# Relational GNN layer with residual norm: the point in each block where a ring segment is cleared, the end of the paired relation sums, and the input check that selects the fast path

A Trainium2 kernel in raw Bass, reviewed for correctness before it was run.

## The reference

~~~python
import numpy as np
import jax
import jax.numpy as jnp
def _softmax(x, axis=-1):
    return jax.nn.softmax(x, axis=axis)
def _gelu(x):
    return jax.nn.gelu(x, approximate=True)
def _silu(x):
    return jax.nn.silu(x)
def _sigmoid(x):
    return jax.nn.sigmoid(x)
def _layernorm(x, axis=-1, eps=1e-05):
    m = jnp.mean(x, axis=axis, keepdims=True)
    v = jnp.var(x, axis=axis, keepdims=True)
    return (x - m) / jnp.sqrt(v + eps)
def _scatter_add(tgt, idx, src, axis=0):
    return tgt.at[idx].add(src)
def _segment_sum(src, seg, n):
    return jax.ops.segment_sum(src, seg, n)
kernel_name = 'mk_gnn_resnorm_d1_gnn_r8_1375a5'
def setup_inputs(seed: int=0):
    np.random.seed(seed)
    _w = jnp.asarray
    def _rec_inputs():
        import jax
        import jax.numpy as jnp
        _gk = jax.random.key(seed)
        x = -0.000202 + 1 * jax.random.normal(jax.random.fold_in(_gk, 1), (6250, 128), jnp.float32)
        _s = jax.random.randint(jax.random.fold_in(_gk, 2), (50000,), 0, 6250, jnp.int32)
        _d = jax.random.randint(jax.random.fold_in(_gk, 3), (50000,), 0, 6250, jnp.int32)
        _loop = jnp.arange(6250, dtype=jnp.int32)
        src = jnp.concatenate([_s, _d, _loop])
        dst = jnp.concatenate([_d, _s, _loop])
        _o = jnp.argsort(dst, stable=True)
        src = src[_o]
        dst = dst[_o]
        edge_type_40 = jax.random.randint(jax.random.fold_in(_gk, 13), (106250,), 0, 40, jnp.int32)
        return (x, src, dst, edge_type_40)
    x, src, dst, edge_type_40 = _rec_inputs()
    def _L0_gnn_setup():
        import jax, jax.numpy as jnp
        import numpy as np
        N, E, D, R = (6250, 200000, 128, 40)
        DIFFUSION_STEPS = 1
        key = jax.random.key(seed)
        ks = jax.random.split(key, 8)
        return {'h': jax.random.normal(ks[0], (N, D), dtype=jnp.float32), 'rFeatures': jax.random.normal(ks[1], (R, D), dtype=jnp.float32), 'relation_weights': jax.random.normal(ks[2], (R, D, D), dtype=jnp.float32) * (1.0 / np.sqrt(D)), 'loop_weight': jax.random.normal(ks[3], (D, D), dtype=jnp.float32) * (1.0 / np.sqrt(D)), 'norm': jax.random.uniform(ks[4], (N, 1), dtype=jnp.float32), 'edge_src': jax.random.randint(ks[5], (E,), 0, N, dtype=jnp.int32), 'edge_dst': jax.random.randint(ks[6], (E,), 0, N, dtype=jnp.int32), 'edge_type': jax.random.randint(ks[7], (E,), 0, R, dtype=jnp.int32)}
    _L0_gnn_all = _L0_gnn_setup()
    _L0_gnn_in = {k: v for k, v in _L0_gnn_all.items() if k in ('rFeatures', 'relation_weights', 'loop_weight')}
    del _L0_gnn_all
    return {'x': x, 'src': src, 'dst': dst, 'edge_type_40': edge_type_40, 'L0_gnn_rFeatures': _L0_gnn_in['rFeatures'], 'L0_gnn_relation_weights': _L0_gnn_in['relation_weights'], 'L0_gnn_loop_weight': _L0_gnn_in['loop_weight']}
def reference(x, src, dst, edge_type_40, L0_gnn_rFeatures, L0_gnn_relation_weights, L0_gnn_loop_weight):
    import jax
    import jax.numpy as jnp
    def _L0_gnn_ref(h, rFeatures, relation_weights, loop_weight, norm, edge_src, edge_dst, edge_type):
        import jax, jax.numpy as jnp
        import numpy as np
        N, E, D, R = (6250, 200000, 128, 40)
        DIFFUSION_STEPS = 1
        n, d = h.shape
        r = relation_weights.shape[0]
        seg = edge_dst.astype(jnp.int32) * r + edge_type.astype(jnp.int32)
        for _ in range(DIFFUSION_STEPS):
            S = jax.ops.segment_sum(h[edge_src], seg, num_segments=n * r).reshape(n, r, d)
            cnt = jax.ops.segment_sum(jnp.ones(edge_src.shape, h.dtype), seg, num_segments=n * r).reshape(n, r)
            agg = jnp.einsum('nrd,rdf->nf', S, relation_weights) + cnt @ rFeatures
            h = agg * norm
        h = jax.nn.relu(h + h @ loop_weight)
        return h
    deg = jnp.maximum(jax.ops.segment_sum(jnp.ones(dst.shape, jnp.float32), dst, num_segments=6250), 1.0)
    deg_isqrt = deg ** (-0.5)
    x = _layernorm(x + _L0_gnn_ref(x, L0_gnn_rFeatures, L0_gnn_relation_weights, L0_gnn_loop_weight, deg_isqrt[:, None], src, dst, edge_type_40), axis=-1)
    return x
_drawn_inputs = setup_inputs
def setup_inputs(seed=0):
    import zlib
    import numpy as np
    out = dict(_drawn_inputs(seed))
    spreads = {}
    factors = {}
    for name, (base, spread) in spreads.items():
        noise = np.random.default_rng([zlib.crc32(name.encode()), seed]).standard_normal(out[name].shape)
        drawn = base * np.exp(spread * noise) if base else spread * noise
        out[name] = jnp.asarray(drawn.astype(out[name].dtype))
    for name, factor in factors.items():
        out[name] = (out[name] * factor).astype(out[name].dtype)
    return out
~~~

## The kernel before

This version failed with a data race:

~~~text
RaceCondition: Single-core race (core 0)
WRITE(ring) without proper synchronization with prior op WRITE(ring) which is DVE instruction #251, but this WRITE is only synchronized with DVE instructions through #239.
Prior Instruction I-23845 : DVE TensorCopy wait:S[sums_done]>=1 out=[dt.float32@ring_set:[[22960, 128], [560, 41], [1, 12]]] in=[dt.float32@zeros_set:[[492, 128], [1, 492]]] 
Current Instruction I-13424 : ACT TensorCopy out=[dt.float32@ring_set:R[Activation_tmp_13429][[22960, 128], [560, 41], [1, 11]]] in=[dt.float32@win_ps1_set+1:[[512, 128], [12, 41], [1, 11]]]  update:S[copied]++1
~~~

Parts that the change does not touch are left out, as marked.

~~~python
from contextlib import ExitStack
import concourse.bass as bass
from concourse import mybir
ALU = mybir.AluOpType
AX = mybir.AxisListType
F32 = mybir.dt.float32
BF16 = mybir.dt.bfloat16
FP16 = mybir.dt.float16
I32 = mybir.dt.int32
F32R = mybir.dt.float32r
P = 128
N, E, D, R = 6250, 106250, 128, 40
EPS = 1e-05
BANK = 512
BLOCK = P
BLOCKS = -(-N // BLOCK)
LAST_ROWS = N - (BLOCKS - 1) * BLOCK
TPB = 17
TILES = BLOCKS * TPB
FULL = E // P
REST = E - FULL * P
assert TILES * P >= E
WIN = 12
COLS = R + 1
SEGS = 4
SEG = BLOCK + WIN
AHEAD = 7
BEHIND = 5
COLS_T = TILES + TPB
POS = 20
POS_LOAD = 4
ROW_LOAD = 16
ROUND_SHIFT = 10
ROUND_MULT = -(-(1 << ROUND_SHIFT) // SEGS)
assert all(b * ROUND_MULT >> ROUND_SHIFT == b // SEGS for b in range(BLOCKS + 1))
HOTS = 8
HALF = 8
HALVES = [range(0, HALF), range(HALF, TPB)]
BANKS = 6
assert AHEAD >= BANKS and HOTS > AHEAD
PAIR = 2
assert HALF % PAIR == 0
SAFE = 6
LAST_SUMS_FROM = 8
LAST_SHARE = 4
FIN_TILE, FIN_LAST_TILES = 3, (10, 13)
FIN_AT, DEG_AT = 8, 16
PAIRED = 44
LN_STEPS = 9
W_LOAD = 5
W_LOADS = R // W_LOAD + 1
CHECKS = 7
CLEARS = range(0, 1), range(1, 2)
USED = -(-E // P)
RAW = 2 * TPB
GROUPS = -(-TPB // 2)
HIGH_AHEAD = 4
LOW_AHEAD = 3
LAST = BLOCKS - 1
FREE_W = 25
PLAIN_BLOCKS = 5
PLAIN = PLAIN_BLOCKS * TPB
BY_ROW = [i * TPB + TPB // 2 for i in (9, 14, 19, 24, 29, 34, 39, 43, 47)] + [-(-E // P) - 1]
BY_ROW_BUFS = 8
X_ROWS = N // P
X_LEFT = N - P * X_ROWS
STAGE = 4
STAGES = X_ROWS // STAGE + 1
assert X_ROWS % STAGE == 0
STAGE_AT = {0: (1, 4, 7, 10, 13, 16), 1: (2, 5, 8, 11, 14)}
STAGED_FIRST = 2
G_NODES = 448
G_CHUNKS = BLOCKS * BLOCK // G_NODES
G_RELS = 4
G_GROUPS = R // G_RELS
G_SETUP = 2
G_STEPS = 3 + R + 3 * G_CHUNKS
assert G_CHUNKS * G_NODES == BLOCKS * BLOCK and G_GROUPS * G_RELS == R
PARTS = 2
assert STAGED_FIRST + sum(len(v) for v in STAGE_AT.values()) == STAGES and PLAIN_BLOCKS >= 4
assert USED > LAST * TPB + LAST_SUMS_FROM and R % W_LOAD == 0 and FREE_W % W_LOAD == 0
def sum_jobs():
    jobs = []
    for c in range(0, PAIRED, 2):
        jobs.append(((c, c + 1), (c + 2) * TPB + SAFE + 1, (c + 3) * TPB + 12))
    jobs.append(((PAIRED,), (PAIRED + 1) * TPB + 13, (PAIRED + 2) * TPB + 9))
    jobs.append(((PAIRED + 1,), (PAIRED + 2) * TPB + 10, (PAIRED + 3) * TPB + 7))
    jobs.append(((PAIRED + 2,), (PAIRED + 3) * TPB + 8, (PAIRED + 4) * TPB + 5))
    jobs.append(((PAIRED + 3,), LAST * TPB + LAST_SUMS_FROM, None))
    return jobs
JOBS = sum_jobs()
JOB_OF = {c: j for j, (blocks, _, _) in enumerate(JOBS) for c in blocks}
assert PAIRED + 3 == LAST - 1
def fin_at(i, k):
    if k == FIN_TILE and i >= 4:
        return i - 4
    if i == LAST and k in FIN_LAST_TILES:
        return LAST - 3 + FIN_LAST_TILES.index(k)
    return None
def bank_users():
    users = []
    for t in range(USED):
        users.append(("tile", t))
        if fin_at(*divmod(t, TPB)) is not None:
            users.append(("fin", fin_at(*divmod(t, TPB))))
    return users + [("fin", LAST - 1)]
USERS = bank_users()
BANK_OF = {user: n % BANKS for n, user in enumerate(USERS)}
LAST_USER = {user: USERS[n - BANKS] for n, user in enumerate(USERS) if n >= BANKS}
def bank_of(t):
    return BANK_OF["tile", t]
def build(nc, x, src_main, src_by_tile, src_rest, dst_main, dst_rest, type_main, type_rest, r_features, relation_w, loop_w, out):
    with ExitStack() as ctx:
        x_parts = nc.dram_tensor("x_parts", [N, PARTS * D], F32, kind="Internal").ap()
        def sb(name, shape, dt):
            return ctx.enter_context(nc.sbuf_tensor(name, shape, dt))
        def psum(name, shape, dt=F32):
            return ctx.enter_context(nc.psum_tensor(name, shape, dt))
        def sem(name):
            return ctx.enter_context(nc.semaphore(name))
        w = sb("w", [P, COLS, D], F32)
        loop = sb("loop", [P, D], F32)
        ident = sb("ident", [P, P], F32)
        ones = sb("ones", [P, P], F32)
        src = sb("src", [P, COLS_T], I32)
        dst_f = sb("dst_f", [P, COLS_T], F32)
        typ_f = sb("typ_f", [P, COLS_T], F32)
        rel_f = sb("rel_f", [P, COLS_T], F32)
        key_f = sb("key_f", [P, COLS_T], F32)
        pos = sb("pos", [1, BLOCKS * POS], I32)
        iota = sb("iota", [P, R * WIN], FP16)
        ring = sb("ring", [P, COLS, SEGS * SEG], F32)
        def pieces(flat):
            at = 0
            while True:
                cols = yield (flat[:, at - cols:at] if at else None)
# ... lines 137 to 143 left out
        dst, typ = (piece(COLS_T).bitcast(I32) for _ in range(2))
        head, head_next, head_seg, head_off, head_gap, blk_i, rounds, pos_2d = (
            piece(POS)[0:BLOCKS].bitcast(I32) for _ in range(8))
        after = piece(TILES)
        iota_i = piece(R * WIN).bitcast(I32)
        zeros = sb("zeros", [P, COLS, WIN], F32)
        worst = sb("worst", [P, CHECKS], F32)
        broken = sb("broken", [P, CHECKS], F32)
        broken_sum = sb("broken_sum", [1, 1], F32)
        general = sb("general", [1, 4], I32)
        piece = pieces_in(ring[:].rearrange("p r n -> p (r n)"))
        g_agg, g_cnt = piece(BLOCKS * BLOCK), piece(BLOCKS * BLOCK)
        g_rows, g_rows_t, g_msg, g_type = (piece(P) for _ in range(4))
        g_hot, g_mask, g_from = piece(G_NODES), piece(R), piece(G_CHUNKS)
# ... lines 158 to 190 left out
        def agg_of(c):
            h = c % 2 if c < PAIRED else 0
            return agg_sb[:, JOB_OF[c] % 2, h * BLOCK:(h + 1) * BLOCK]
        def degree_of(c):
            h = c % 2 if c < PAIRED else 0
            return agg_sb[:, JOB_OF[c] % 2, 2 * BLOCK + h:2 * BLOCK + h + 1]
        free_banks = [b for b in range(BANKS) if b not in (BANK_OF["fin", LAST - 1], BANK_OF["fin", LAST - 2])]
# ... lines 198 to 204 left out
        g_degree = agg_sb[:, 0, 2 * BLOCK:2 * BLOCK + 1]
        broken_ps = banks[2][0:1, 0:CHECKS]
        lo_ps = banks[0:2]
        edges_loaded = sem("edges_loaded")
# ... lines 209 to 249 left out
        merged = sem("merged")
        cleared = sem("cleared")
        sums_done = sem("sums_done")
        agg_ready = sem("agg_ready")
# ... lines 254 to 260 left out
        def at_least(eng, s, v):
            if not isinstance(v, int) or v > 0:
                eng.wait_ge(s, v)
        def known(i, low):
            return not isinstance(i, int) or i >= low
        def known_less(i, high):
            return not isinstance(i, int) or i < high
        def seg_start(eng, block):
# ... lines 269 to 276 left out
        def tiles_of(i):
            return min(TPB, USED - i * TPB) if isinstance(i, int) else TPB
        def gathers_into(k, t):
            return len([n for n in range(k, t + 1, TPB) if n not in BY_ROW])
        def rows_in_tile(t):
            return min(P, E - t * P)
        def group_of(t):
            return t // TPB * GROUPS + t % TPB // 2
# ... lines 285 to 295 left out
        def pair_rows(i, j):
            n = min(2 * j + 2, tiles_of(i)) - 2 * j
            at = slice(2 * j, 2 * j + n)
            if isinstance(i, int):
# ... lines 300 to 303 left out
        def window(eng, regs, i, k):
            if k % POS_LOAD == 0:
                n = min(POS_LOAD, TPB - k)
                at = i * POS + k
                eng.load(regs[k:k + n], pos[0:1, at:at + n] if isinstance(i, int) else pos[0:1, bass.ds(at, n)])
# ... lines 309 to 327 left out
        def g_finish(eng, step):
            step(4, False, False, True)
            with eng.Fori(5, BLOCKS + 2) as i:
                step(i, False, False, True)
            for i in range(BLOCKS + 2, BLOCKS + 4):
                step(i, False, False, True)
        block = ctx.enter_context(nc.Block())
        @block.sync
        def _(sp):
# ... lines 337 to 369 left out
            def in_order():
# ... lines 371 to 379 left out
                for j, t in enumerate(BY_ROW):
# ... lines 381 to 383 left out
                    for p in range(rows_in_tile(t)):
                        if p % ROW_LOAD == 0:
                            n = min(ROW_LOAD, rows_in_tile(t) - p)
                            sp.load(index[0:n], by_row_src[0:1, j % BY_ROW_BUFS, p:p + n])
                        row = sp.snap(index[p % ROW_LOAD], min_val=0, max_val=N - 1)
# ... lines 389 to 449 left out
                for k in range(TPB):
                    pool.wait_ge(gathered[k], 16)
                pool.wait_ge(g_step, G_SETUP)
                pool.wait_ge(g_idx, 16)
                g_gather()
                want, then = (pool.alloc_register(f"g_want{n}") for n in range(2))
                pool.reg_mov(then, 2 * 16)
                with pool.Fori(1, TILES):
                    pool.reg_mov(want, then)
                    pool.wait_ge(g_idx, want)
                    pool.reg_add(then, want, 16)
                    g_gather()
            path(pool, in_order, in_general)
        @block.scalar
        def _(act):
            act.wait_ge(padded, 2)
            for t, skip in ((head, 0), (head_next, 1)):
                whole_blocks, more = divmod(FULL - skip, TPB)
                act.dma_start(t[0:whole_blocks, 0:TPB], dst_main[0, skip:skip + whole_blocks * TPB].rearrange(
                    "(b k) -> b k", k=TPB)).then_inc(heads_loaded, 16)
                act.dma_start(t[whole_blocks:whole_blocks + 1, 0:more], dst_main[
                    0:1, skip + whole_blocks * TPB:FULL]).then_inc(heads_loaded, 16)
                act.dma_start(t[whole_blocks:whole_blocks + 1, more:more + 1], dst_rest[0:1, :]).then_inc(heads_loaded, 16)
            act.wait_ge(zeros_done, 1)
            clear_ring(nc.scalar.copy, CLEARS[1])
            def stage_high_part(n):
                act.wait_ge(stage_loaded[n % 2], (n // 2 + 1) * 16)
                if n >= 2:
                    act.wait_ge(staged[n % 2], n // 2 * 16)
                p, rows_each, _, _ = stage_rows(n)
                nc.scalar.copy(x_out[0:p, n % 2, 0:rows_each, 0], x_in[0:p, n % 2, 0:rows_each]).then_inc(stage_high, 1)
            def high(i, j):
                at, whole = pair_rows(i, j)
                for k in range(at.start, at.stop):
                    act.wait_ge(gathered[k], (i + 1) * 16)
                nc.scalar.copy(rows[:, at, 0], whole).then_inc(high_done, 1)
            regs = [act.alloc_register(f"act_pos{k}") for k in range(TPB)]
            def step(i, tiles, sums, fin):
                if tiles and isinstance(i, int):
                    act.wait_ge(pos_ready, 16)
                for k in range(TPB):
                    if tiles and k < tiles_of(i):
                        t = i * TPB + k
                        if k % 2 == 0:
                            ahead, j = pair_ahead(i, k, HIGH_AHEAD)
                            if isinstance(ahead, int) and ahead < PLAIN_BLOCKS:
                                high(ahead, j)
                        if k == 0:
                            if isinstance(i, int) and i == 0:
                                act.wait_ge(ring_zero, len(CLEARS))
                            if known(i, 2):
                                act.wait_ge(cleared, i - 1)
                        if isinstance(i, int) and k in STAGE_AT.get(i, ()):
                            stage_high_part(stage_of(i, k))
                        start = window(act, regs, i, k)
                        act.wait_ge(tile_done, t + 1)
                        at_least(act, copied, t)
                        nc.scalar.copy(ring[:, :, bass.ds(start + 1, WIN - 1)],
                                       win_ps[bank_of(t)][:, :, 1:WIN]).then_inc(copied, 1)
                    if tiles and fin_at(i, k) is not None:
                        copy_fin(fin_at(i, k), fin_ps(fin_at(i, k)))
                    if tiles:
                        for j, (_, _, end) in enumerate(JOBS):
                            if end == i * TPB + k:
                                copy_sums(j)
                    if fin:
                        c = i - 4
                        if k == 5:
                            act.wait_ge(ln, c * LN_STEPS + 1)
                            nc.scalar.sqrt(deg_root[:], deg[:]).then_inc(rooted, 1)
                        if k == 10 and known_less(i, BLOCKS + 3):
                            act.wait_ge(ln, c * LN_STEPS + 4)
                            nxt = x[(c + 1) * P:min((c + 2) * P, N), :] if isinstance(c, int) else x[
                                bass.ds((c + 1) * P, P), :]
                            act.dma_start(x_blk[0:nxt.shape[0], :], nxt).then_inc(x_blk_loaded, 16)
                        if k == 12:
                            act.wait_ge(ln, c * LN_STEPS + 7)
                            nc.scalar.sqrt(var_root[:], var_eps[:]).then_inc(rooted, 1)
                        if k == 16:
                            act.wait_ge(ln, (c + 1) * LN_STEPS)
                            to = out[c * P:min((c + 1) * P, N), :] if isinstance(c, int) else out[bass.ds(c * P, P), :]
                            act.dma_start(to, out_sb[0:to.shape[0], :]).then_inc(stored, 16)
            def copy_sums(j):
                blocks, _, _ = JOBS[j]
                act.wait_ge(sums_done, j + 1)
                if j >= 2:
                    act.wait_ge(fin_done, JOBS[j - 2][0][-1] + 1)
                    act.wait_ge(ln, JOBS[j - 2][0][-1] * LN_STEPS + 1)
                if len(blocks) == 2:
                    nc.scalar.copy(agg_sb[:, j % 2], agg_ps[j % 2][:, 0:2 * BLOCK + 2]).then_inc(agg_ready, 1)
                else:
                    nc.scalar.copy(agg_sb[:, j % 2, 2 * BLOCK:2 * BLOCK + 1], degrees_of(j, 0))
                    nc.scalar.copy(agg_sb[:, j % 2, 0:BLOCK], sums_of(j)).then_inc(agg_ready, 1)
            def copy_fin(c, ps):
                act.wait_ge(fin_done, c + 1)
                at_least(act, ln, (c - 1) * LN_STEPS + 3)
                nc.scalar.copy(fin_sb[:], ps).then_inc(fin_copied, 1)
            def g_turn(t):
                act.wait_ge(g_turned, t + 1)
                nc.scalar.copy(g_rows_t, g_turn_ps).then_inc(g_copied, 1)
            def g_finish_step(i, tiles, sums, fin):
                c = i - 4
# ... lines 552 to 564 left out
            def next_x(c):
                n = min(P, N - (c + 1) * P)
                act.wait_ge(ln, c * LN_STEPS + 4)
                act.dma_start(x_blk[0:n, :], x[(c + 1) * P:(c + 1) * P + n, :]).then_inc(x_blk_loaded, 16)
            def root_and_store(c):
                n = min(P, N - c * P)
                act.wait_ge(ln, c * LN_STEPS + 7)
                nc.scalar.sqrt(var_root[:], var_eps[:]).then_inc(rooted, 1)
# ... lines 573 to 591 left out
            def in_order():
                for n in range(STAGED_FIRST):
                    stage_high_part(n)
                for j in range(HIGH_AHEAD):
                    high(0, j)
                run(act, step)
                drain()
            path(act, in_order, in_general)
            act.wait_ge(stored, BLOCKS * 16)
        @block.vector
        def _(dve):
            done = [0]
            def chain(ins):
                done[0] += 1
                ins.then_inc(meta, 1)
                dve.wait_ge(meta, done[0])
            nc.vector.memset(zeros[:], 0.0).then_inc(zeros_done, 1)
            nc.vector.memset(hot_type[:, :, R:], 0.0).then_inc(types_padded, 1)
            dve.wait_ge(iota_done, 1)
            nc.vector.tensor_copy(iota[:], iota_i)
            dve.wait_ge(zeros_done, 1)
            clear_ring(nc.vector.tensor_copy, CLEARS[0])
            dve.wait_ge(edges_loaded, 4 * 16)
            nc.vector.tensor_copy(typ_f[:], typ)
            chain(nc.vector.tensor_copy(dst_f[:], dst))
            dve.wait_ge(lo_spread, 1)
            half = COLS_T // 2
            for b in range(2):
                c = slice(b * half, (b + 1) * half)
                ins = nc.vector.tensor_tensor(rel_f[:, c], dst_f[:, c], lo_ps[b][:, 0:half], ALU.subtract)
            chain(ins)
            chain(nc.vector.scalar_tensor_tensor(out=key_f[:], in0=typ_f[:], scalar=float(WIN), in1=rel_f[:],
                                                 op0=ALU.mult, op1=ALU.add))
            first = half - 1
            nc.vector.tensor_tensor(after[:, 0:first], dst_f[:, 0:first], lo_ps[0][:, 1:half], ALU.subtract)
            chain(nc.vector.tensor_tensor(after[:, first:TILES], dst_f[:, first:TILES],
                                          lo_ps[1][:, 0:TILES - first], ALU.subtract))
            chain(nc.vector.memset(worst[:], 0.0))
            nc.vector.tensor_reduce(worst[:, 0:1], rel_f[:, 0:TILES], AX.X, ALU.min)
            nc.vector.tensor_reduce(worst[:, 1:2], after, AX.X, ALU.max)
            dve.wait_ge(heads_loaded, 6 * 16)
            tiles = slice(0, TPB)
            nc.vector.tensor_scalar(head_seg[:, tiles], head[:, tiles], 7, None, ALU.arith_shift_right)
            nc.vector.tensor_scalar(head_off[:, tiles], head[:, tiles], BLOCK - 1, None, ALU.bitwise_and)
            chain(nc.vector.tensor_tensor(head_gap[:, tiles], head_next[:, tiles], head[:, tiles], ALU.subtract))
            nc.vector.tensor_reduce(worst[0:BLOCKS, 2:3], head_gap[:, tiles], AX.X, ALU.max)
            nc.vector.tensor_copy(worst[0:1, 3:4], head[0:1, 0:1])
            chain(nc.vector.tensor_tensor(rounds[:, tiles], head_seg[:, tiles], blk_i[:, tiles], ALU.subtract))
            nc.vector.tensor_reduce(worst[0:BLOCKS, 4:5], rounds[:, tiles], AX.X, ALU.max)
            nc.vector.tensor_reduce(worst[0:BLOCKS, 5:6], rounds[:, tiles], AX.X, ALU.min)
            chain(nc.vector.tensor_reduce(worst[0:BLOCKS, 6:7], rounds[:, SAFE:TPB], AX.X, ALU.min))
            for n, (op, limit) in enumerate(((ALU.is_lt, 0), (ALU.is_gt, 0), (ALU.is_gt, WIN - 1), (ALU.is_gt, WIN - 1),
                                             (ALU.is_gt, 1), (ALU.is_lt, -1), (ALU.is_lt, 0))):
                ins = nc.vector.tensor_scalar(broken[:, n:n + 1], worst[:, n:n + 1], float(limit), None, op)
            ins.then_inc(broken_done, 1)
            dve.wait_ge(broken_summed, 1)
            chain(nc.vector.reduce_sum(broken_sum[:], broken_ps, AX.X))
            nc.vector.tensor_copy(general[0:1, 0:1], broken_sum[:]).then_inc(path_known, 1)
            nc.vector.scalar_tensor_tensor(out=head_off[:, tiles], in0=head_seg[:, tiles], scalar=float(SEG),
                                           in1=head_off[:, tiles], op0=ALU.mult, op1=ALU.add)
            chain(nc.vector.tensor_scalar(rounds[:, tiles], head_seg[:, tiles], float(ROUND_MULT), None, ALU.mult))
            chain(nc.vector.tensor_scalar(rounds[:, tiles], rounds[:, tiles], ROUND_SHIFT, None, ALU.arith_shift_right))
            nc.vector.scalar_tensor_tensor(out=pos_2d[:, tiles], in0=rounds[:, tiles], scalar=-float(SEGS * SEG),
                                           in1=head_off[:, tiles], op0=ALU.mult, op1=ALU.add).then_inc(pos_done, 1)
            dve.wait_ge(const_done, 2)
            dve.wait_ge(loop_loaded, 16)
            nc.vector.tensor_tensor(loop[:], loop[:], ident[:], ALU.add).then_inc(loop_done, 1)
            regs = [dve.alloc_register(f"dve_pos{k}") for k in range(TPB)]
            def stage_low_part(n):
                dve.wait_ge(stage_high, n + 1)
                p, rows_each, _, _ = stage_rows(n)
                high_part, low_part = (x_out[0:p, n % 2, 0:rows_each, part] for part in range(PARTS))
                nc.vector.tensor_tensor(low_part, x_in[0:p, n % 2, 0:rows_each], high_part.bitcast(F32),
                                        ALU.subtract).then_inc(stage_low, 1)
            def low(i, j):
                at, whole = pair_rows(i, j)
                dve.wait_ge(high_done, i * GROUPS + j + 1)
                nc.vector.tensor_tensor(rows[:, at, 1], whole, rows[:, at, 0].bitcast(F32), ALU.subtract).then_inc(low_done, 1)
            def one_hot(t, buffer):
                nc.vector.tensor_scalar(hot[:, buffer], iota[:], key_f[:, column(t)], None, ALU.is_equal).then_inc(
                    hot_ready, 1)
            def one_hot_types(i, h):
                ks, t = HALVES[h], i * TPB + HALVES[h][0]
                n = len(ks)
                ts = slice(t, t + n) if isinstance(t, int) else bass.ds(t, n)
                at = slice(ks[0], ks[0] + n)
                nc.vector.tensor_tensor(
                    hot_node[:, at], iota[:, 0:WIN].unsqueeze(1).to_broadcast([P, n, WIN]),
                    rel_f[:, ts].unsqueeze(2).to_broadcast([P, n, WIN]), ALU.is_equal)
                nc.vector.tensor_tensor(
                    hot_type[:, at, 0:R], iota[:, 0:R].unsqueeze(1).to_broadcast([P, n, R]),
                    typ_f[:, ts].unsqueeze(2).to_broadcast([P, n, R]), ALU.is_equal).then_inc(types_ready, 1)
            def finish(c, k, degree, ps=fin_sb, n=P):
                if k == 4:
                    if ps is fin_sb:
                        dve.wait_ge(fin_copied, c + 1)
                    else:
                        dve.wait_ge(last_counted, 1)
                    nc.vector.tensor_scalar(deg[0:n], degree[0:n], 1.0, None, ALU.max).then_inc(ln, 1)
                if k == 6:
                    dve.wait_ge(rooted, 2 * c + 1)
                    nc.vector.reciprocal(norm[:], deg_root[:]).then_inc(ln, 1)
                if k == 7:
                    dve.wait_ge(ln, c * LN_STEPS + 2)
                    if ps is not fin_sb:
                        dve.wait_ge(fin_done, c + 1)
                    nc.vector.tensor_scalar(h_sb[0:n], ps[0:n, 0:D], norm[0:n], 0.0, ALU.mult, ALU.max).then_inc(ln, 1)
                if k == 8:
                    dve.wait_ge(ln, c * LN_STEPS + 3)
                    dve.wait_ge(x_blk_loaded, (c + 1) * 16)
                    nc.vector.tensor_tensor(y_sb[:], h_sb[:], x_blk[:], ALU.add).then_inc(ln, 1)
                if k == 9:
                    dve.wait_ge(ln, c * LN_STEPS + 4)
                    nc.vector.reduce_sum(y_sum[:], y_sb[:], AX.X).then_inc(ln, 1)
                if k == 10:
                    dve.wait_ge(ln, c * LN_STEPS + 5)
                    nc.vector.tensor_scalar(y_mid[:], y_sb[:], float(D), y_sum[:], ALU.mult, ALU.subtract).then_inc(ln, 1)
                if k == 11:
                    dve.wait_ge(ln, c * LN_STEPS + 6)
                    nc.vector.tensor_tensor_reduce(out=h_sb[:], in0=y_mid[:], in1=y_mid[:], scale=1.0 / D ** 3, scalar=EPS,
                                                   op0=ALU.mult, op1=ALU.add, accum_out=var_eps[:]).then_inc(ln, 1)
                if k == 13:
                    dve.wait_ge(rooted, 2 * c + 2)
                    nc.vector.reciprocal(rstd[:], var_root[:]).then_inc(ln, 1)
                if k == 14:
                    dve.wait_ge(ln, c * LN_STEPS + 8)
                    at_least(dve, stored, c * 16)
                    nc.vector.tensor_scalar(out_sb[:], y_mid[:], rstd[:], 1.0 / D, ALU.mult, ALU.mult).then_inc(ln, 1)
            def merge(i, tiles):
                dve.wait_ge(added, i * TPB + SAFE if tiles else USED)
                if not tiles:
                    dve.wait_ge(copied, USED)
                head, tail = seg_start(dve, i - 1), seg_start(dve, i - 2)
                nc.vector.tensor_tensor(
                    ring[:, :, bass.ds(head, WIN)], ring[:, :, bass.ds(head, WIN)],
                    ring[:, :, bass.ds(tail + BLOCK, WIN)], ALU.add).then_inc(merged, 1)
            def clear(i):
                if known(i, 3):
                    dve.wait_ge(merged, i - 1)
                    dve.wait_ge(sums_done, JOB_OF[i - 3] + 1)
                old = seg_start(dve, i - 3 if known(i, 3) else i + 2)
                nc.vector.tensor_copy(ring[:, :, bass.ds(old, WIN)], zeros[:])
                nc.vector.tensor_copy(ring[:, :, bass.ds(old + BLOCK, WIN)], zeros[:]).then_inc(cleared, 1)
            def step(i, tiles, sums, fin):
                c = i - 4
                for k in range(TPB):
                    if sums and known(i, 2) and k == SAFE:
                        merge(i, tiles)
                    if tiles and k < tiles_of(i):
                        t = i * TPB + k
                        if k % 2 == 0:
                            ahead, j = pair_ahead(i, k, LOW_AHEAD)
                            if isinstance(ahead, int) and ahead < PLAIN_BLOCKS:
                                low(ahead, j)
                        if k == 4:
                            one_hot_types(i, 1)
                        if k == 14 and known_less(i, LAST) and i != 2:
                            clear(i)
                        if k == 13 and known_less(i, LAST):
                            one_hot_types(i + 1, 0)
                        if isinstance(i, int) and k in STAGE_AT.get(i, ()):
                            stage_low_part(stage_of(i, k))
                        start = window(dve, regs, i, k)
                        dve.wait_ge(copied, t + 1)
                        at_least(dve, added, t)
                        if k == 0 and known(i, 2):
                            dve.wait_ge(cleared, i - 1)
                        a = ring[:, :, bass.ds(start, 1)]
                        last = min(t + BEHIND, USED - 1)
                        dve.wait_ge(gather_issued, last + 1 - len([n for n in BY_ROW if n <= last]))
                        nc.vector.tensor_tensor(a, a, win_ps[bank_of(t)][:, :, 0:1], ALU.add).then_inc(added, 1)
                        if known_less(t + AHEAD, USED):
                            one_hot(t + AHEAD, (t + AHEAD) % HOTS)
                    if fin:
                        finish(c, k, degree_of(c) if tiles else g_degree)
            def drain():
                merge(LAST + 1, False)
                for c in range(LAST - 3, LAST):
                    for k in range(TPB):
                        finish(c, k, degree_of(c))
                for k in range(TPB):
                    finish(LAST, k, last_fin_ps[:, D:D + 1], last_fin_ps, LAST_ROWS)
            def in_order():
                one_hot_types(0, 0)
                for t in range(AHEAD):
                    one_hot(t, t % HOTS)
                for n in range(STAGED_FIRST):
                    stage_low_part(n)
                for j in range(LOW_AHEAD):
                    low(0, j)
                dve.wait_ge(pos_ready, 16)
                dve.wait_ge(ring_zero, len(CLEARS))
                run(dve, step)
                drain()
            def g_tile(t):
                n = [t * G_STEPS + G_SETUP]
                def then(ins):
                    n[0] = n[0] + 1
                    ins.then_inc(g_step, 1)
                    dve.wait_ge(g_step, n[0])
                then(nc.vector.tensor_scalar(g_mask, iota[:, 0:R], typ_f[:, column(t)], None, ALU.is_equal))
                then(nc.vector.tensor_scalar(g_type, iota[:, 0:P], typ_f[:, column(t)], None, ALU.is_equal))
                then(nc.vector.tensor_scalar(g_from, iota[:, 0:G_CHUNKS], -float(G_NODES), dst_f[:, column(t)], ALU.mult,
                                             ALU.add))
                for r in range(R):
                    if r % G_RELS == 0:
                        dve.wait_ge(g_products, t * G_GROUPS + r // G_RELS + 1)
                    product = g_prod_ps[:, r % G_RELS * D:(r % G_RELS + 1) * D]
                    if r == 0:
                        then(nc.vector.tensor_scalar(g_msg, product, g_mask[:, 0:1], None, ALU.mult))
                    else:
                        then(nc.vector.scalar_tensor_tensor(out=g_msg, in0=product, scalar=g_mask[:, r:r + 1], in1=g_msg,
                                                            op0=ALU.mult, op1=ALU.add))
                for q in range(G_CHUNKS):
                    then(nc.vector.tensor_scalar(g_hot, iota[:, 0:G_NODES], g_from[:, q:q + 1], None, ALU.is_equal))
                    dve.wait_ge(g_parts, t * G_CHUNKS + q + 1)
                    at = slice(q * G_NODES, (q + 1) * G_NODES)
# ... lines 809 to 822 left out
        def _(pe):
# ... lines 824 to 833 left out
            def tile(i, k):
                t = i * TPB + k
                if k % PAIR == 0:
                    if k in (0, HALF):
                        pe.wait_ge(types_ready, 2 * i + 1 + k // HALF)
                    pair = range(t, i * TPB + min(k + PAIR, tiles_of(i)))
                    before = [LAST_USER["tile", n] for n in pair if ("tile", n) in LAST_USER]
                    pe.wait_ge(hot_ready, pair[-1] + 1)
                    at_least(pe, added, max([n + 1 for user, n in before if user == "tile"], default=0))
                    at_least(pe, fin_copied, max([c + 1 for user, c in before if user == "fin"], default=0))
                    for n in pair:
                        nc.tensor.matmul(banks[bank_of(n)][:, R * WIN:COLS * WIN], hot_type[:, n % TPB],
                                         hot_node[:, n % TPB], start=True, stop=True)
                if not known_less(i, PLAIN_BLOCKS) or not isinstance(i, int):
                    if t in BY_ROW:
                        pe.wait_ge(by_row_landed[BY_ROW.index(t)], rows_in_tile(t) * 16)
# ... lines 850 to 877 left out
            def finish_sums(c, ps):
                pe.wait_ge(agg_ready, JOB_OF[c] + 1)
                kind, n = LAST_USER["fin", c]
                pe.wait_ge(added if kind == "tile" else fin_copied, n + 1)
                if isinstance(c, int) and c == 0:
                    pe.wait_ge(loop_done, 1)
                nc.tensor.matmul(ps, agg_of(c), loop[:], start=True, stop=True).then_inc(fin_done, 1)
            def step(i, tiles, sums, fin):
                for k in range(TPB):
                    if tiles and k < tiles_of(i):
                        tile(i, k)
                    if fin_at(i, k) is not None and k < tiles_of(i):
                        finish_sums(fin_at(i, k), fin_ps(fin_at(i, k)))
                    for j, (_, begin, end) in enumerate(JOBS):
                        if begin == i * TPB + k:
                            sums_from(j)
                        if end is None and begin <= i * TPB + k < USED:
                            at = (i * TPB + k - begin) * LAST_SHARE
                            relations(range(at, at + LAST_SHARE), j)
                        elif end is not None and begin <= i * TPB + k < end:
                            n = i * TPB + k - begin
                            relations(range(COLS * n // (end - begin), COLS * (n + 1) // (end - begin)), j)
# ... lines 900 to 937 left out
            def in_general():
# ... lines 939 to 941 left out
                pe.wait_ge(g_step, G_SETUP + TILES * G_STEPS)
                for c in range(BLOCKS):
                    g_sums(c)
            def in_order():
# ... lines 946 to 948 left out
def run(eng, step):
    for i in range(BLOCKS):
        step(i, True, i >= 1, i >= 4)
_OUT = (N, D)
def kernel(x, src, dst, edge_type_40, L0_gnn_rFeatures, L0_gnn_relation_weights, L0_gnn_loop_weight):
# ... lines 954 to 967 left out
    args = [nc.dram_tensor(k, a.shape, mybir.dt.from_np(a.dtype), kind="ExternalInput").ap() for k, a in arrays.items()]
    out = nc.dram_tensor("out", _OUT, F32, kind="ExternalOutput").ap()
# ... lines 970 to 973 left out
~~~

## The change

The ring of four segments is reused every four blocks, so the borders of a segment must be zero before a tile of the next block writes there. The change clears at tile `CLEAR_AT` of each block and makes both writers of the ring wait for that clear at the tile after it. The paired relation sums end just before the clear, so the segment being freed has been read by then. A new eighth check sends any input whose first eleven tiles of a block already reach the next block to the general path.

~~~diff
--- before.py
+++ after.py
@@ -45,12 +45,13 @@
 LAST_SHARE = 4
 FIN_TILE, FIN_LAST_TILES = 3, (10, 13)
 FIN_AT, DEG_AT = 8, 16
 PAIRED = 44
+CLEAR_AT = 10
 LN_STEPS = 9
 W_LOAD = 5
 W_LOADS = R // W_LOAD + 1
-CHECKS = 7
+CHECKS = 8
 CLEARS = range(0, 1), range(1, 2)
 USED = -(-E // P)
 RAW = 2 * TPB
 GROUPS = -(-TPB // 2)
@@ -81,10 +82,10 @@
 assert USED > LAST * TPB + LAST_SUMS_FROM and R % W_LOAD == 0 and FREE_W % W_LOAD == 0
 def sum_jobs():
     jobs = []
     for c in range(0, PAIRED, 2):
-        jobs.append(((c, c + 1), (c + 2) * TPB + SAFE + 1, (c + 3) * TPB + 12))
-    jobs.append(((PAIRED,), (PAIRED + 1) * TPB + 13, (PAIRED + 2) * TPB + 9))
+        jobs.append(((c, c + 1), (c + 2) * TPB + SAFE + 1, (c + 3) * TPB + CLEAR_AT - 1))
+    jobs.append(((PAIRED,), (PAIRED + 1) * TPB + CLEAR_AT, (PAIRED + 2) * TPB + 9))
     jobs.append(((PAIRED + 1,), (PAIRED + 2) * TPB + 10, (PAIRED + 3) * TPB + 7))
     jobs.append(((PAIRED + 2,), (PAIRED + 3) * TPB + 8, (PAIRED + 4) * TPB + 5))
     jobs.append(((PAIRED + 3,), LAST * TPB + LAST_SUMS_FROM, None))
     return jobs
@@ -496,10 +497,10 @@
                                 high(ahead, j)
                         if k == 0:
                             if isinstance(i, int) and i == 0:
                                 act.wait_ge(ring_zero, len(CLEARS))
-                            if known(i, 2):
-                                act.wait_ge(cleared, i - 1)
+                        if k == CLEAR_AT + 1 and 1 <= i < LAST:
+                            act.wait_ge(cleared, i)
                         if isinstance(i, int) and k in STAGE_AT.get(i, ()):
                             stage_high_part(stage_of(i, k))
                         start = window(act, regs, i, k)
                         act.wait_ge(tile_done, t + 1)
@@ -638,11 +639,12 @@
             nc.vector.tensor_copy(worst[0:1, 3:4], head[0:1, 0:1])
             chain(nc.vector.tensor_tensor(rounds[:, tiles], head_seg[:, tiles], blk_i[:, tiles], ALU.subtract))
             nc.vector.tensor_reduce(worst[0:BLOCKS, 4:5], rounds[:, tiles], AX.X, ALU.max)
             nc.vector.tensor_reduce(worst[0:BLOCKS, 5:6], rounds[:, tiles], AX.X, ALU.min)
-            chain(nc.vector.tensor_reduce(worst[0:BLOCKS, 6:7], rounds[:, SAFE:TPB], AX.X, ALU.min))
+            nc.vector.tensor_reduce(worst[0:BLOCKS, 6:7], rounds[:, SAFE:TPB], AX.X, ALU.min)
+            chain(nc.vector.tensor_reduce(worst[0:BLOCKS, 7:8], rounds[:, 0:CLEAR_AT + 1], AX.X, ALU.max))
             for n, (op, limit) in enumerate(((ALU.is_lt, 0), (ALU.is_gt, 0), (ALU.is_gt, WIN - 1), (ALU.is_gt, WIN - 1),
-                                             (ALU.is_gt, 1), (ALU.is_lt, -1), (ALU.is_lt, 0))):
+                                             (ALU.is_gt, 1), (ALU.is_lt, -1), (ALU.is_lt, 0), (ALU.is_gt, 0))):
                 ins = nc.vector.tensor_scalar(broken[:, n:n + 1], worst[:, n:n + 1], float(limit), None, op)
             ins.then_inc(broken_done, 1)
             dve.wait_ge(broken_summed, 1)
             chain(nc.vector.reduce_sum(broken_sum[:], broken_ps, AX.X))
@@ -744,19 +746,19 @@
                             if isinstance(ahead, int) and ahead < PLAIN_BLOCKS:
                                 low(ahead, j)
                         if k == 4:
                             one_hot_types(i, 1)
-                        if k == 14 and known_less(i, LAST) and i != 2:
+                        if k == CLEAR_AT and known_less(i, LAST) and i != 2:
                             clear(i)
                         if k == 13 and known_less(i, LAST):
                             one_hot_types(i + 1, 0)
                         if isinstance(i, int) and k in STAGE_AT.get(i, ()):
                             stage_low_part(stage_of(i, k))
                         start = window(dve, regs, i, k)
                         dve.wait_ge(copied, t + 1)
                         at_least(dve, added, t)
-                        if k == 0 and known(i, 2):
-                            dve.wait_ge(cleared, i - 1)
+                        if k == CLEAR_AT + 1 and 1 <= i < LAST:
+                            dve.wait_ge(cleared, i)
                         a = ring[:, :, bass.ds(start, 1)]
                         last = min(t + BEHIND, USED - 1)
                         dve.wait_ge(gather_issued, last + 1 - len([n for n in BY_ROW if n <= last]))
                         nc.vector.tensor_tensor(a, a, win_ps[bank_of(t)][:, :, 0:1], ALU.add).then_inc(added, 1)
~~~

## The check

The check is the build for the chip, then a run in the instruction-level simulator with its race detector on. The run must end, and the outputs must be finite and agree with the reference within bounds. The ways it can end:

A. it passes
B. a data race: two accesses to the same memory (SBUF, PSUM or DRAM) that nothing orders, a PSUM bank conflict among them
C. a semaphore race: a wait that different increments can meet, or an increment or clear that is not ordered with a wait and can change what the wait sees
D. deadlock or hang: instructions wait on each other for ever, whether the build finds the cycle, the simulator stops, or the run times out
E. NaN or inf turns up in an output or on the way
F. wrong values: finite, but they differ from the reference by more than the check allows
G. a read of memory that was never written or still holds another tile's data, or an access out of bounds
H. the build refuses the kernel: no space, an operand or instruction that the hardware rules do not allow, or a check of the builder such as low-precision accumulation
I. the chip stops the program with an error

## The review, before the run

**Ring, clear against ScalarE window copies (riskiest).** For i ≥ 3, `clear(i)` zeroes the head and tail of the segment of block i-3, which is also that of block i+1. A tile of step i writes there only if its head lies in block i+1. The new reduction over `rounds[:, 0:CLEAR_AT + 1]` with `(ALU.is_gt, 0)` rules this out for k = 0..10 on the fast path. From k = 11 ScalarE first passes `act.wait_ge(cleared, i)`.

Counts: `clear` runs for i = 0, 1, 3, 4, …, 47.
- After `clear(0)` the semaphore is 1, and after `clear(1)` it is 2. After `clear(i)` with i ≥ 3 it is i.
- Step 1 needs 1 (segment 2), step 2 needs 2 (segment 3), and step 3 needs 3 (segment 0 again).
- Step 47 needs 47, which covers block 48. Step 48 has no next block.
- Step 0 can reach only segments 0 and 1, covered by `ring_zero`.

The increment sits on the second of two VectorE copies. The first copy is earlier on the same engine, and the old report counts synchronisation "through" an instruction number, so both are covered. This orders the reported pair, the clear waiting on `sums_done>=1` (`clear(3)`) and a step-3 window copy.

**Ring, the other direction.** Tile writes to block i-3 end at step i-2, k < 6, by check 6. VectorE has waited on `copied` and `added` for those tiles. The tail of i-3 was read by `merge(i-1)`, and `merged >= i-1` holds after the merge at k = 6. Removing the k = 0 waits loses nothing, because block i's clear was already awaited at k = 11 of step i-1.

**Ring, TensorE reads.** Pair (c, c+1) runs from `(c+2)*17+7` to `(c+3)*17+9` exclusive: 19 tiles for 41 relations, the last at k = 8 of step c+3. `clear(c+3)` at k = 10 waits on that job's `sums_done`. Block 44 now starts at `45*17+10`, one tile after the last pair's copy point; the old spacing was the same. Its merge is at step 45, k = 6. The later jobs are unchanged.

**Deadlock.** Before `clear` at k = 10, VectorE has added tile 9. That needs TensorE's tile 9, which TensorE issues after the k = 8 relations. ScalarE copies tile 10 before it waits at k = 11, so VectorE can finish k = 10. The staging calls at step 1, k = 11 need only old clears. No cycle found.

**`agg_sb` reuse.** `copy_sums(j)` moves to k = 9 of step c+3. Its `fin_done` and `ln` waits concern block c-3, finished at step c+1. `finish_sums(c)` comes at step c+4, k = 3. Safe.

**Checks.** `worst`, `broken` and `broken_ps` are sized by `CHECKS`, now 8, and the limit list has eight entries. `worst` is zeroed before the reductions. The new reduction carries the chain, so `rounds` is overwritten only after it completes. The Vector engine page of the Trainium skill says same-engine order alone does not make a read-after-write safe; the chain supplies the wait.

**Does the fast path still run?** A tile at k = 10 expects its head about 75 nodes into its block. Reaching the next block needs a drift of some 53 nodes, near 900 edges. The cumulative degree spread peaks near 160 edges, so random inputs stay on the fast path.

**Values.** Adjacent heads differ by at most 11. Columns not cleared are therefore overwritten by successive windows, and the first head in a segment falls inside the cleared 12 columns.

**Least trust.** The earlier report stopped the run around step 3, so the copies, finishes and drain after that are unproven by it. `sums_from` and `relations` are not shown. The sums and degrees of a pair appear to share a PSUM tensor; the PSUM page of the Trainium skill says a starting matmul clears the written bits of the whole bank in its quadrants, so their order matters. The change does not touch that order.

Chances: A 0.79, B 0.08, C 0.01, D 0.03, E 0.01, F 0.05, G 0.01, H 0.01, I 0.01.
Forecast: A

## The result

The version deadlocked.

~~~text
DeadlockException: Deadlock detected!
simulate(): machine quiescent with 38 timeline(s) still parked — deadlock:
  core 0 I-22735: parked on SemWait { wait: SyncWait { sync_type: semaphore, id: 184, ant_name: Some("ln"), wait_mode: sem_ge_imm, wait_value: Some(408), wait_reg: None }, receive_overhead_ns: 8 }
  core 0 I-22737: parked on DeviceAcquire { device: Engine { engine: Activation, component: WAIT_STAGE }, role: OTHER, parts: DeviceParts { mask: 65535, mode: 0 } }
  core 0 I-33886: parked on SemWait { wait: SyncWait { sync_type: semaphore, id: 176, ant_name: Some("copied"), wait_mode: sem_ge_imm, wait_value: Some(831), wait_reg: None }, receive_overhead_ns: 11 }
  core 0 I-40352: parked on DeviceAcquire { device: Engine { engine: PE, component: WAIT_STAGE }, role: OTHER, parts: DeviceParts { mask: 65535, mode: 0 } }
  core 0 I-40352: parked on SemWait { wait: SyncWait { sync_type: semaphore, id: 178, ant_name: Some("merged"), wait_mode: sem_ge_imm, wait_value: Some(48), wait_reg: None }, receive_overhead_ns: 29 }
  core 0 I-40353: parked on DeviceAcquire { device: Engine { engine: PE, component: WAIT_STAGE }, role: OTHER, parts: DeviceParts { mask: 65535, mode: 0 } }
  core 0 I-40354: parked on DeviceAcquire { device: Engine { engine: PE, component: WAIT_STAGE }, role: OTHER, parts: DeviceParts { mask: 65535, mode: 0 } }
  core 0 I-40355: parked on DeviceAcquire { device: Engine { engine: PE, component: WAIT_STAGE }, role: OTHER, parts: DeviceParts { mask: 65535, mode: 0 } }
  core 0 I-40356: parked on DeviceAcquire { device: Engine { engine: PE, component: WAIT_STAGE }, role: OTHER, parts: DeviceParts { mask: 65535, mode: 0 } }
  core 0 I-40357: parked on DeviceAcquire { device: Engine { engine: PE, component: WAIT_STAGE }, role: OTHER, parts: DeviceParts { mask: 65535, mode: 0 } }
  core 0 I-40358: parked on DeviceAcquire { device: Engine { engine: PE, component: WAIT_STAGE }, role: OTHER, parts: DeviceParts { mask: 65535, mode: 0 } }
  core 0 I-40359: parked on DeviceAcquire { device: Engine { engine: PE, component: WAIT_STAGE }, role: OTHER, parts: DeviceParts { mask: 65535, mode: 0 } }
  core 0 I-40948: parked on SemWait { wait: SyncWait { sync_type: semaphore, id: 97, ant_name: Some("barrier_Pool_Activation_PE_DVE_SP_release"), wait_mode: sem_ge_imm, wait_value: Some(1), wait_reg: None }, receive_overhead_ns: 0 }
  core 0 I-40950: parked on SemWait { wait: SyncWait { sync_type: semaphore, id: 96, ant_name: Some("barrier_Pool_Activation_PE_DVE_SP_gather"), wait_mode: sem_ge_imm, wait_value: Some(4), wait_reg: None }, receive_overhead_ns: 8 }
[cut]
~~~

## The repair

A later version passed the same check. Against the failing version:

~~~diff
--- before.py
+++ after.py
@@ -501,19 +501,19 @@
                         if k == CLEAR_AT + 1 and 1 <= i < LAST:
                             act.wait_ge(cleared, i)
                         if isinstance(i, int) and k in STAGE_AT.get(i, ()):
                             stage_high_part(stage_of(i, k))
                         start = window(act, regs, i, k)
                         act.wait_ge(tile_done, t + 1)
                         at_least(act, copied, t)
                         nc.scalar.copy(ring[:, :, bass.ds(start + 1, WIN - 1)],
                                        win_ps[bank_of(t)][:, :, 1:WIN]).then_inc(copied, 1)
-                    if tiles and fin_at(i, k) is not None:
+                    if tiles and fin_at(i, k) not in (None, LAST - 2):
                         copy_fin(fin_at(i, k), fin_ps(fin_at(i, k)))
                     if tiles:
                         for j, (_, _, end) in enumerate(JOBS):
                             if end == i * TPB + k:
                                 copy_sums(j)
                     if fin:
                         c = i - 4
                         if k == 5:
                             act.wait_ge(ln, c * LN_STEPS + 1)
~~~

## Why

The cycle is between ScalarE and VectorE in the last step. The lines that cause it are unchanged by the diff.

**Where ScalarE stands.** `BLOCKS` is 49, so `LAST` is 48. `USED` is 831, so step 48 has 831 - 816 = 15 tiles, k = 0 to 14. `fin_at` with `FIN_LAST_TILES` `(10, 13)` gives block 45 at step 48, k = 10, and block 46 at k = 13. At k = 13 ScalarE copies tile 829, which brings `copied` to 830, and then calls `copy_fin(46)`. Its line `at_least(act, ln, (c - 1) * LN_STEPS + 3)` asks for 45 * 9 + 3 = 408. That is the printed wait on `ln`. The copy of tile 830, which brings `copied` to 831, comes later in ScalarE's code, at k = 14.

**Where VectorE stands.** `ln` reaches 408 at the third `ln` increment of `finish(45)`, at its k == 7. In `step`, `c = i - 4`, so step 48 finishes block 44 only. `finish(45)` is in `drain()`, behind all of step 48. Before the drain, VectorE must pass `dve.wait_ge(copied, t + 1)` for t = 830, which is 831, the second printed wait. By then `finish(44)` has run through k = 13, so `ln` stands at 44 * 9 + 8 = 404.

ScalarE's wait therefore stands before the copy VectorE needs, and VectorE's wait stands before the increment ScalarE needs. Neither can move.

There is a second edge of the same kind. `finish(45)` also needs `rooted` at 2 * 45 + 1 = 91, while ScalarE's two roots per block make 90 by k = 12 of step 48. Any further root must come after the blocked `copy_fin`.

The parked `merged` wait for 48 is a consequence. Steps 2 to 48 give 47 increments, and the 48th is the merge in VectorE's drain. TensorE waits for it.

**Why only now.** The earlier run stopped at a race whose prior write waited for `sums_done` at 1 and starts at the ring's first column, which is `clear(3)`. This run reached step 48 with no race in the printed report. The deadlock lines were already present in the earlier version.

**The repair.** Its only changed line, `if tiles and fin_at(i, k) not in (None, LAST - 2):`, drops `copy_fin(46)` from step 48. ScalarE then goes on to tile 830, VectorE can add it, enter its drain and finish block 45. Block 45's own copy at k = 10 stays. It needs 44 * 9 + 3 = 399, which `finish(44)` supplies inside step 48 at k = 7.

This is a cure. The wait that keeps `fin_sb` from being overwritten while `finish` still reads it stays in `copy_fin`; the repair drops the copy at step 48, k = 13. TensorE's product for block 46 stays at k = 13, and no listed user of its bank follows within six entries of `USERS`.

**Not settled.** `finish(46)` still waits for `fin_copied` at 47, and the repaired version passes, so some line left out, presumably in ScalarE's drain, makes that copy. The repair changes no other line, so that line stood in the failing version too, where the copy appeared twice in the code. The tool does not name the engine of the `copied` wait. VectorE follows from the printed code, where the wait at tile 830 precedes `dve.wait_ge(copied, USED)`.

## On a chip

Yes: the cycle lies in the kernel's own semaphore waits, so ScalarE and VectorE would wait on each other on the chip too and the run would end in a timeout. This rests on the code and on the Trainium skill's page "Debugging Trainium Hangs", which lists an unsatisfiable set of semaphore waits as a cause of a hang; no chip run is shown.

## The review in hindsight

The review missed the fault. Under "Deadlock" it traced tiles 8 to 11 around the moved clear and closed with "No cycle found." That covered one place in a middle step, not the last step, which follows another schedule.

The general rule it used was in the `agg_sb` paragraph: "`finish_sums(c)` comes at step c+4, k = 3." It holds for the paired blocks which that paragraph was about. It does not hold for the last blocks, which the review did not trace: the printed `fin_at` places blocks 45 and 46 in step 48, while VectorE's `finish` for them is in `drain()`. Putting c = 46 into `(c - 1) * LN_STEPS + 3` gives 408, and counting VectorE's `ln` in step 48 gives at most 405. With that, ScalarE's wait before tile 830 is visibly unsatisfiable. Every line needed was printed.

The paragraph "Least trust" did say that "the copies, finishes and drain after that are unproven", which was the right region. It then turned to lines left out and to PSUM bits, did no count there, and left D at 0.03. Its clear counts and the ordering of the old race are not contradicted by the run.

## What to carry to other kernels

When a version fixes an early failure, code after the old stopping point is unproven, and unchanged lines there need the same trace as changed ones. Count waits with real numbers in the last steps and the drain, above all where work is moved forward from the drain on some engines and not on others. For each such wait, find the increment that meets it and check that the engine making it does not first need something the waiter issues later.
